# Attention, FFN, selective state-space scan and mixture of experts, fused

A Trainium2 kernel in raw Bass, and a series of changes to it. Each change is traced through the code, then its result is given.

The kernel keeps the residual `X` in SBUF and runs four stages over 1024 tokens: attention, an FFN, a selective scan and a mixture of experts with a shared expert. Each engine has its own instruction stream, and semaphores with explicit counts order all of them. In the scan, 16 steps of four states each pass from `spread` on the tensor engine to `dBu` and the scan on the vector engine, to `Ch` on the Pool engine, and back to `sum_states`, which accumulates a batch in banks 6 and 7. The scalar engine computes `dA`, copies `Csb`, and stores each finished batch into `ys`, raising `a_ys`. Buffers of two slots are recycled by counts that start with a credit of 4.

## The inputs

The reference program's inputs, by name, type and shape:

~~~text
x: float32 [4, 256, 256]
ctx_1024: float32 [4, 256, 128]
L0_xattn_Wq: float32 [128, 128]
L0_xattn_bq: float32 [128]
L0_xattn_Wk: float32 [128, 128]
L0_xattn_bk: float32 [128]
L0_ffn_W0: float32 [1024, 256]
L0_ffn_bias0: float32 [1024]
L0_ffn_W1: float32 [256, 1024]
L0_ffn_bias1: float32 [256]
L1_xattn_in_proj_w: float32 [256, 128]
L1_xattn_conv_w: float32 [256, 1, 4]
L1_xattn_conv_b: float32 [256]
L1_xattn_x_proj_w: float32 [40, 256]
L1_xattn_dt_proj_w: float32 [256, 8]
L1_xattn_dt_proj_b: float32 [256]
L1_xattn_A_log: float32 [256, 16]
L1_xattn_D: float32 [256]
L1_ffn_gate_w: float32 [64, 256]
L1_ffn_gu_w: float32 [64, 128, 256]
L1_ffn_dp_w: float32 [64, 256, 64]
L1_ffn_sh_gate_w: float32 [64, 256]
L1_ffn_sh_up_w: float32 [64, 256]
L1_ffn_sh_down_w: float32 [256, 64]
L1_ffn_sh_gate1_w: float32 [1, 256]
~~~

## The kernel

This version passes the check below. Parts that the changes do not touch are left out, as marked.

~~~python
from contextlib import ExitStack
import concourse.bass as bass
from concourse import mybir
ALU = mybir.AluOpType
ACT = mybir.ActivationFunctionType
F32 = mybir.dt.float32
F32R = mybir.dt.float32r
F16 = mybir.dt.float16
AX_X = mybir.AxisListType.X
P = 128
B, L, D = 4, 256, 256
C = 128
T = B * L
NT = T // P
HALF = 512
F = 1024
FT = F // P
NS = 16
NG = 4
SPB = NS // NG
STEPS = B * SPB
R = 8
LO = 64
XROWS = LO + R + 2 * NS
NE, NI = 64, 64
NP = NE // 2
GW = NE + 1
EPS = 1e-5
LOWEST = -3.0e38
BQ, BK, B0, CW, CB, DB, AL, DD = 0, 1, 2, 10, 18, 20, 22, 54
NCOL = 56
def build(nc, x_in, ctx_in, wqk_in, cols_in, inproj_in, xproj_in, dtproj_in, w0_in, w1_in, b1_in,
          gate_in, experts_in, shared_in, shdown_in, wrow, out):
    with ExitStack() as stack:
        def sb(name, shape, dt, at=stack):
            return at.enter_context(nc.sbuf_tensor(name, shape, dt))
        def sem(name):
            return stack.enter_context(nc.semaphore(name))
        PS = stack.enter_context(nc.psum_tensor("PS", [P, 8, HALF], F32))
        X = sb("X", [P, NT, D], F32)
        XN = sb("XN", [P, NT, D], F32)
        cols = sb("cols", [P, NCOL + 1], F32)
        ident = sb("ident", [P, P], F32)
        ident16 = sb("ident16", [P, P], F16)
        stats = sb("stats", [P, NT, 6], F32)
        mv = sb("mv", [P, NT, 2], F32)
        std = sb("std", [P, NT], F32)
        rstd = sb("rstd", [P, NT], F32)
        silz = sb("silz", [P, NT, D], F32)
        ys = sb("ys", [P, NT, L], F32)
        XT = sb("XT", [P, 2, T], F32)
        gate = sb("gate", [P, 2, GW], F32)
# ... lines 53 to 67 left out
        dt = sb("dt", [P, 2, T], F32, early)
        dtu = sb("dtu", [P, 2, T], F32, early)
        attn = ExitStack()
        ctxT = sb("ctxT", [P, T], F32, attn)
        qT = sb("qT", [P, T], F32, attn)
        kT = sb("kT", [P, T], F32, attn)
        xpad = sb("xpad", [P, 2, B, L + 3], F32, attn)
        att = sb("att", [P, B, 2, L], F32, attn)
        attT = sb("attT", [P, B, 2, L], F32, attn)
        w0hi = sb("w0hi", [P, 2, F], F32R, attn)
        w0lo = sb("w0lo", [P, 2, F], F32R, attn)
        w1hi = sb("w1hi", [P, FT, D], F32R, attn)
        w1lo = sb("w1lo", [P, FT, D], F32R, attn)
        b1 = sb("b1", [P, D], F32, attn)
        XN16 = sb("XN16", [P, NT, D], F16, attn)
        XTr = sb("XTr", [P, 2, T], F32R, attn)
        hid16 = sb("hid16", [P, 4, HALF], F16, attn)
        hid = sb("hid", [P, FT, HALF], F32R, attn)
        e16 = sb("e16", [P, NT, D], F16, attn)
        negmx = sb("negmx", [P, B, 2], F32, attn)
        esum = sb("esum", [P, B, 2], F32, attn)
        rsum = sb("rsum", [P, B, 2], F32, attn)
        attn.close()
        scan = ExitStack()
        dA = sb("dA", [P, 2, 2, NG, L], F32, scan)
        dBu = sb("dBu", [P, 2, 2, NG, L], F32, scan)
        h = sb("h", [P, 2, 2, NG, L], F32, scan)
        Ch = sb("Ch", [P, 2, 2, NG, L], F32, scan)
        Csb = sb("Csb", [P, 2, NG, L], F32, scan)
        scan.close()
        moe = ExitStack()
        XThi = sb("XThi", [P, 2, T], F32R, moe)
        XTlo = sb("XTlo", [P, 2, T], F32R, moe)
        logit = sb("logit", [P, NT, GW], F32, moe)
        top = sb("top", [P, NT, 8], F32, moe)
        rest = sb("rest", [P, NT, NE], F32, moe)
        chosen = sb("chosen", [P, NT, NE], F32, moe)
# ... lines 105 to 143 left out
        (t_qk, a_qk, t_xin, a_xin, v_conv, a_u, t_xt, v_xt, t_en, v_mx, a_ex, v_att, t_attT, a_attT,
         t_xm, v_x1, t_xdbl, v_xd, v_dtlow, t_dt, a_e, v_r, v_dt, a_A, v_negA, v_w0, v_w1, t_x16, v_x16, t_up,
         a_gelu, v_hid, t_dn, v_x2, a_silz) = (sem(n) for n in (
             "t_qk a_qk t_xin a_xin v_conv a_u t_xt v_xt t_en v_mx a_ex v_att t_attT a_attT t_xm v_x1 "
             "t_xdbl v_xd v_dtlow t_dt a_e v_r v_dt a_A v_negA v_w0 v_w1 t_x16 v_x16 t_up a_gelu "
             "v_hid t_dn v_x2 a_silz").split())
        (t_B, t_C, a_C, a_dA, v_dBu, v_scan, g_Ch, t_ys, a_ys, v_gated, t_yT, v_x3, g_dA0) = (sem(n) for n in
# ... lines 151 to 156 left out
        CREDIT = 4
# ... lines 158 to 162 left out
        def _(sp):
# ... lines 164 to 179 left out
            with sp.Fori(1, NP // 2) as q:
                for i in range(2):
                    sp.wait_ge(g_gu, 2 * q - 1 + i)
                    sp.wait_ge(g_dp, 2 * q - 1 + i)
                    sp.dma_start(raw[i][:, :], experts_in[bass.ds(2 * q + i, 1)].rearrange("o p n -> (o p) n")).then_inc(d_raw[i], 16)
                    sp.wait_ge(t_wbc, 2 * (2 * q - 1 + i))
                    sp.dma_start(f32r(wr4[i][:, :]), wrow[bass.ds(4 * q + 2 * i, 2)].rearrange("e s t -> (e s) t")).then_inc(d_wr4[i], 16)
            for b in range(B):
                sp.wait_ge(v_x4, b + 1)
# ... lines 189 to 191 left out
        def _(pool):
            g = [0]
            def link(ins):
                g[0] += 1
                ins.then_inc(g_self, 1)
                pool.wait_ge(g_self, g[0])
# ... lines 198 to 207 left out
            nc.gpsimd.tensor_copy(sel[:, :, :], sel1[:, :].unsqueeze(2).broadcast_to([XROWS, 2 * NS, P])).then_inc(g_sel, 1)
            pool.wait_ge(v_x2, B)
            nc.gpsimd.memset(dA[:, :, :, :, 0:1], 0.0).then_inc(g_dA0, 1)
            pool.sem_inc(g_Ch, CREDIT)
            with pool.Fori(0, B) as b:
                for j in range(SPB):
                    for c in range(2):
                        pool.wait_ge(a_C, SPB * b + (j + 1))
                        pool.wait_ge(v_scan, 2 * SPB * b + (2 * j + c + 1 + CREDIT))
                        pool.wait_ge(t_ys, 2 * SPB * b + (2 * j + c + 1))
                        nc.gpsimd.tensor_tensor(Ch[:, j % 2, c], h[:, j % 2, c], Csb[:, j % 2],
                                                ALU.mult).then_inc(g_Ch, 1)
# ... lines 220 to 230 left out
            nc.gpsimd.tensor_tensor(shdlo[:, :], shdraw[:, :], f32r(shdhi[:, :]), ALU.subtract).then_inc(g_shw, 1)
            def split_gu(i, turn):
                pool.wait_ge(v_gu, turn + 1)
                nc.gpsimd.tensor_tensor(gulo[i][:, :, :, :].rearrange("p k g m -> p (k g m)"), raw[i][:, 0:4 * P],
                                        f32r(guhi[i][:, :, :, :]).rearrange("p k g m -> p (k g m)"), ALU.subtract).then_inc(g_gu, 1)
            def split_dp(i, turn):
                pool.wait_ge(v_dp, turn + 1)
                nc.gpsimd.tensor_tensor(dplo[i][:, :], raw[i][:, 4 * P:], f32r(dphi[i][:, :]), ALU.subtract).then_inc(g_dp, 1)
            def lo_of_act(m, k, first=False):
                pool.wait_ge(a_ahi, k + 1)
                if not first:
                    pool.wait_ge(t_down, k - 1)
                nc.gpsimd.tensor_tensor(alo[m][:, :], act2[m][:, :], f32r(ahi[m][:, :]), ALU.subtract).then_inc(g_alo, 1)
# ... lines 244 to 261 left out
        def _(act):
            a = [0]
            def link(ins):
                a[0] += 1
                ins.then_inc(a_self, 1)
                act.wait_ge(a_self, a[0])
# ... lines 268 to 271 left out
            def root(i):
                act.wait_ge(v_var[i], 1)
                nc.scalar.activation(std[:, :], mv[:, :, 1], ACT.Sqrt, bias=cols[:, NCOL:NCOL + 1]).then_inc(a_std[i], 1)
# ... lines 275 to 280 left out
            for i in range(4):
                act.wait_ge(t_xin, i + 1)
                nc.scalar.activation(xpad[:, i // 2, 2 * (i % 2):2 * (i % 2) + 2, 3:],
                                     PS[:, 4 + i].rearrange("p (b l) -> p b l", b=2), ACT.Copy).then_inc(a_xin, 1)
            act.wait_ge(v_eps, 1)
            root(0)
# ... lines 287 to 296 left out
            for b in range(B):
                act.wait_ge(t_attT, b + 1)
                nc.scalar.activation(attT[:, b].rearrange("p m l -> p (m l)"), PS[:, 2 + b % 2], ACT.Copy).then_inc(a_attT, 1)
            for c in range(2):
                act.wait_ge(v_r, c + 1)
                link(nc.scalar.activation(dtu[:, c], dt[:, c], ACT.Abs))
                nc.scalar.activation(dtu[:, c], dtu[:, c], ACT.Exp, scale=-1.0).then_inc(a_e, 1)
            act.wait_ge(a_e, 2)
            act.wait_ge(t_xm, B)
            for c in range(2):
                nc.scalar.activation(XT[:, c], dtu[:, c], ACT.Ln, bias=1.0).then_inc(a_e, 1)
            root(1)
            for k in range(2 * FT):
# ... lines 310 to 318 left out
            act.wait_ge(v_negA, 1)
            act.wait_ge(v_dt, 2)
            def step(b, j, y_of=None):
                act.wait_ge(t_C, SPB * b + (j + 1))
                act.wait_ge(g_Ch, 2 * SPB * b + (2 * j + 2))
                act.wait_ge(v_scan, 2 * SPB * b + (2 * j + 2))
                if y_of is not None:
                    act.wait_ge(t_ys, 2 * SPB * b + CREDIT)
                nc.scalar.activation(Csb[:, j % 2].rearrange("p n l -> p (n l)"),
                                     PS[:, 4:6].rearrange("p h t -> p (h t)"), ACT.Copy).then_inc(a_C, 1)
                if y_of is not None:
                    nc.scalar.activation(ys[:, bass.ds(2 * y_of, 2), :], PS[:, 6:8, 0:L], ACT.Copy).then_inc(a_ys, 1)
                for c in range(2):
                    for n in range(NG):
                        s = j * NG + n
                        ins = nc.scalar.activation(dA[:, j % 2, c, n, 1:], dt[:, c, bass.ds(b * L + 1, L - 1)], ACT.Exp,
                                                   scale=negA[:, c, s:s + 1])
                    ins.then_inc(a_dA, 1)
            for j in range(SPB):
                step(0, j)
            with act.Fori(1, B) as b:
                for j in range(SPB):
                    step(b, j, y_of=b - 1 if j == 1 else None)
            act.wait_ge(t_ys, 2 * STEPS + CREDIT)
            nc.scalar.activation(ys[:, 2 * B - 2:2 * B, :], PS[:, 6:8, 0:L], ACT.Copy).then_inc(a_ys, 1)
            root(3)
            for b in range(B):
                act.wait_ge(t_hT, b + 1)
                nc.scalar.activation(XT[:, :, b * L:(b + 1) * L], PS[:, 4 + b].rearrange("p (k l) -> p k l", k=2), ACT.Copy).then_inc(a_hT, 1)
            act.wait_ge(v_top, 1)
            for t in range(NT):
                nc.scalar.activation(pexp[:, t], logit[:, t, 0:NE], ACT.Exp, bias=nmax[:, t:t + 1]).then_inc(a_pexp, 1)
            nc.scalar.activation(sg[:, :], logit[:, :, NE], ACT.Exp, scale=-1.0).then_inc(a_pexp, 1)
            for m in range(2):
                act.wait_ge(t_sgT, m + 1)
                nc.scalar.activation(sgT[:, m * HALF:(m + 1) * HALF], PS[0:NI, 6 + m], ACT.Copy).then_inc(a_sgT, 1)
            def silu_and_hi(m, k, rows, first=False):
                act.wait_ge(t_gate, k + 1)
                if not first:
                    act.wait_ge(v_act1, k - 1)
                nc.scalar.activation(sil[m][0:rows, :], PS[0:rows, 4], ACT.Silu).then_inc(a_sil, 1)
                act.wait_ge(v_act2, k + 1)
                if not first:
                    act.wait_ge(t_down, k - 1)
                nc.scalar.activation(ahi[m][0:rows, :], act2[m][0:rows, :], ACT.Copy).then_inc(a_ahi, 1)
            for m in range(2):
                silu_and_hi(m, m, NI, first=True)
# ... lines 366 to 368 left out
            for i in range(4):
                act.wait_ge(t_down, 2 * NP + 2)
                nc.scalar.activation(moT[:, i // 2, (i % 2) * HALF:(i % 2 + 1) * HALF], PS[:, i], ACT.Copy).then_inc(a_mo, 1)
        @block.vector
        def _(dve):
            v = [0]
            def link(ins):
                v[0] += 1
                ins.then_inc(v_self, 1)
                dve.wait_ge(v_self, v[0])
            def moments(i):
                for t in range(NT):
                    last = nc.vector.bn_stats(stats[:, t], X[:, t])
                link(last)
                for t in range(NT):
                    last = nc.vector.bn_aggr(mv[:, t], stats[:, t])
                last.then_inc(v_var[i], 1)
            def normalise(i, dst):
                dve.wait_ge(a_std[i], 1)
                link(nc.vector.reciprocal(rstd[:, :], std[:, :]))
                for t in range(NT):
                    nc.vector.tensor_scalar(dst[:, t], X[:, t], mv[:, t, 0:1], rstd[:, t:t + 1],
                                            ALU.subtract, ALU.mult).then_inc(v_ln[i], 1)
# ... lines 392 to 395 left out
            for c in range(2):
                dve.wait_ge(a_xin, 2 * c + 2)
                acc = dt[:, c].rearrange("p (b l) -> p b l", b=B)
                link(nc.vector.tensor_scalar(acc, xpad[:, c, :, 0:L], cols[:, CW + 4 * c:CW + 4 * c + 1], None, ALU.mult))
                for k in range(1, 4):
                    ins = nc.vector.scalar_tensor_tensor(acc, xpad[:, c, :, k:k + L], cols[:, CW + 4 * c + k:CW + 4 * c + k + 1],
                                                         acc, ALU.mult, ALU.add)
                    if k < 3:
                        link(ins)
# ... lines 405 to 427 left out
            for b in range(B):
                dve.wait_ge(t_en, b + 1)
                link(nc.vector.reduce_max(negmx[:, b], PS[:, 4 + b].rearrange("p (m l) -> p m l", m=2), AX_X))
                nc.vector.tensor_scalar(negmx[:, b], negmx[:, b], -1.0, None, ALU.mult).then_inc(v_mx, 1)
            for b in range(B):
                dve.wait_ge(a_ex, 2 * b + 2)
                link(nc.vector.reciprocal(rsum[:, b], esum[:, b]))
                for m in range(2):
                    nc.vector.tensor_scalar(att[:, b, m], att[:, b, m], rsum[:, b, m:m + 1], None, ALU.mult).then_inc(v_att, 1)
            for m in range(2):
                dve.wait_ge(t_xdbl, m + 1)
# ... lines 439 to 442 left out
            dve.wait_ge(a_A, 1)
            nc.vector.tensor_scalar(negA[:, :, :], negA[:, :, :], -1.0, None, ALU.mult).then_inc(v_negA, 1)
            for b in range(B):
                dve.wait_ge(t_xm, b + 1)
                ins = nc.vector.tensor_tensor(X[:, 2 * b:2 * b + 2], PS[:, 4 + b % 2].rearrange("p (m l) -> p m l", m=2),
                                              X[:, 2 * b:2 * b + 2], ALU.add)
                ins.then_inc(v_x1, 1)
            dve.wait_ge(v_x1, B)
            moments(1)
            for c in range(2):
                dve.wait_ge(t_dt, c + 1)
                nc.vector.tensor_scalar(dt[:, c], PS[:, 6 * c:6 * c + 2].rearrange("p h t -> p (h t)"),
                                        cols[:, DB + c:DB + c + 1], None, ALU.add).then_inc(v_r, 1)
            normalise(1, XN16)
            for b in range(B):
                dve.wait_ge(t_x16, b + 1)
                nc.vector.tensor_copy(XTr[:, :, b * L:(b + 1) * L],
                                      PS[:, 4 + b, 0:L].bitcast(F16).rearrange("p (k l) -> p k l", k=2)).then_inc(v_x16, 1)
            for c in range(2):
                dve.wait_ge(a_e, 3 + c)
                e, ln = dtu[:, c], XT[:, c]
                link(nc.vector.scalar_tensor_tensor(dt[:, c], dt[:, c], 0.0, ln, ALU.max, ALU.add))
                link(nc.vector.tensor_scalar(ln, e, 1.0, -1.0, ALU.add, ALU.add))
                link(nc.vector.tensor_tensor(ln, e, ln, ALU.subtract))
                link(nc.vector.tensor_tensor(dt[:, c], dt[:, c], ln, ALU.add))
                nc.vector.tensor_tensor(dtu[:, c], dt[:, c], u[:, c], ALU.mult).then_inc(v_dt, 1)
            for hf in range(2):
                for f in range(FT):
                    k = hf * FT + f
                    dve.wait_ge(a_gelu, k + 1)
                    if hf:
                        dve.wait_ge(t_dn, 2)
                    nc.vector.tensor_copy(hid[:, f], hid16[:, k % 4]).then_inc(v_hid, 1)
                for i in range(2):
                    dve.wait_ge(t_dn, 2 * hf + i + 1)
                    t0 = 4 * hf + 2 * i
                    link(nc.vector.tensor_tensor(e16[:, t0:t0 + 2], PS[:, 4 + 2 * hf + i].rearrange("p (m l) -> p m l", m=2),
                                                 b1[:, :].unsqueeze(1).broadcast_to([P, 2, D]), ALU.add))
                    nc.vector.tensor_tensor(X[:, t0:t0 + 2], e16[:, t0:t0 + 2], X[:, t0:t0 + 2], ALU.add).then_inc(v_x2, 1)
            dve.wait_ge(v_x2, B)
            moments(2)
            normalise(2, XN)
            dve.sem_inc(v_scan, CREDIT)
            dve.sem_inc(v_dBu, CREDIT)
            dve.wait_ge(v_dt, 2)
            with dve.Fori(0, B) as b:
                for j in range(SPB):
                    dve.wait_ge(t_B, SPB * b + (j + 1))
                    for c in range(2):
                        nc.vector.tensor_tensor(dBu[:, j % 2, c], PS[:, 2 * (j % 2):2 * (j % 2) + 2].rearrange("p h (n l) -> p (h n) l", n=2),
                                                dtu[:, c, bass.ds(b * L, L)].unsqueeze(1).broadcast_to([P, NG, L]),
                                                ALU.mult).then_inc(v_dBu, 1)
                    for c in range(2):
                        dve.wait_ge(v_dBu, 2 * SPB * b + (2 * j + c + 1 + CREDIT))
                        dve.wait_ge(a_dA, 2 * SPB * b + (2 * j + c + 1))
                        dve.wait_ge(g_Ch, 2 * SPB * b + (2 * j + c + 1))
                        nc.vector.tensor_tensor_scan(h[:, j % 2, c].rearrange("p n l -> p (n l)"),
                                                     dA[:, j % 2, c].rearrange("p n l -> p (n l)"),
                                                     dBu[:, j % 2, c].rearrange("p n l -> p (n l)"),
                                                     0.0, ALU.mult, ALU.add).then_inc(v_scan, 1)
            dve.wait_ge(a_silz, 1)
            for b in range(B):
                dve.wait_ge(a_ys, b + 1)
                nc.vector.tensor_tensor(ys[:, 2 * b:2 * b + 2], ys[:, 2 * b:2 * b + 2], silz[:, 2 * b:2 * b + 2],
                                        ALU.mult).then_inc(v_gated, 1)
            for b in range(B):
                dve.wait_ge(t_yT, b + 1)
                nc.vector.tensor_tensor(X[:, 2 * b:2 * b + 2], PS[:, b].rearrange("p (m l) -> p m l", m=2),
                                        X[:, 2 * b:2 * b + 2], ALU.add).then_inc(v_x3, 1)
            dve.wait_ge(v_x3, B)
            moments(3)
            dve.wait_ge(d_sh, 32)
            nc.vector.tensor_copy(shhi[:, :, :, :].rearrange("p k g i -> p (k g i)"), shraw[:, :]).then_inc(v_shw, 1)
            nc.vector.tensor_copy(shdhi[:, :], shdraw[:, :]).then_inc(v_shw, 1)
            normalise(3, XN)
            for b in range(B):
                dve.wait_ge(a_hT, b + 1)
                tok = slice(b * L, (b + 1) * L)
                link(nc.vector.tensor_copy(XThi[:, :, tok], XT[:, :, tok]))
                nc.vector.tensor_tensor(XTlo[:, :, tok], XT[:, :, tok], f32r(XThi[:, :, tok]), ALU.subtract).then_inc(v_hT, 1)
            for m in range(2):
# ... lines 524 to 529 left out
            link(ins)
            nc.vector.tensor_scalar(nmax[:, :], top[:, :, 0], -1.0, None, ALU.mult).then_inc(v_top, 1)
            for t in range(NT):
                ins = nc.vector.match_replace(rest[:, t], top[:, t], logit[:, t, 0:NE], LOWEST)
# ... lines 534 to 539 left out
            for s in range(2):
                nc.vector.tensor_tensor(W2[:, :, s], chosen[:, :, :], wrec[:, :].unsqueeze(2).broadcast_to([P, NT, NE]),
                                        ALU.mult).then_inc(v_W, 1)
            link(nc.vector.tensor_scalar(sg[:, :], sg[:, :], 1.0, None, ALU.add))
            link(nc.vector.reciprocal(sg[:, :], sg[:, :]))
            nc.vector.tensor_copy(sgb[:, :, :], sg[:, :].unsqueeze(2).broadcast_to([P, NT, NI])).then_inc(v_sg, 1)
            for m in range(2):
# ... lines 547 to 549 left out
                nc.vector.tensor_tensor(Wst[NE:P, tok], PS[NE:P, 2 + m], f32r(Wst[NE:P, tok]), ALU.subtract).then_inc(v_WT, 1)
            def gu_hi(i, turn, rounds):
                dve.wait_ge(d_raw[i], 16 * rounds)
                if turn is not 0:
                    dve.wait_ge(t_up2, 2 * turn)
                nc.vector.tensor_copy(guhi[i][:, :, :, :].rearrange("p k g m -> p (k g m)"), raw[i][:, 0:4 * P]).then_inc(v_gu, 1)
            def dp_hi(i, turn):
                if turn is not 0:
                    dve.wait_ge(t_down, 2 * turn)
                nc.vector.tensor_copy(dphi[i][:, :], raw[i][:, 4 * P:]).then_inc(v_dp, 1)
            def activations(m, k, rows, first=False):
# ... lines 561 to 587 left out
            for b in range(B):
                dve.wait_ge(t_moT, b + 1)
                nc.vector.tensor_tensor(X[:, 2 * b:2 * b + 2], PS[:, 4 + b].rearrange("p (m l) -> p m l", m=2),
                                        X[:, 2 * b:2 * b + 2], ALU.add).then_inc(v_x4, 1)
        @block.tensor
        def _(pe):
            mm = nc.tensor.matmul
            def tok(m):
                return slice(m * HALF, (m + 1) * HALF)
# ... lines 597 to 625 left out
            for b in range(B):
                pe.wait_ge(v_att, 2 * b + 2)
                if b < 2:
                    pe.wait_ge(v_xt, b + 3)
                else:
                    pe.wait_ge(a_attT, b - 1)
                for n in range(2):
# ... lines 633 to 636 left out
            for c in range(2):
                if c:
                    pe.wait_ge(a_ex, 2 * B)
                for m in range(2):
                    pe.wait_ge(v_xd, 2 if c == 0 else m + 1)
                    ins = mm(PS[:, 6 * c + m], dtproj[:, c * P:(c + 1) * P], dtlow[:, tok(m)], start=True, stop=True)
                ins.then_inc(t_dt, 1)
            for b in range(B):
                pe.wait_ge(a_attT, b + 1)
                if b < 2:
                    pe.wait_ge(a_ex, 2 * b + 2)
                else:
                    pe.wait_ge(v_x1, b - 1)
                for m in range(2):
                    for n in range(2):
                        ins = mm(PS[:, 4 + b % 2, m * L:(m + 1) * L], XT[:, n, b * L + m * P:b * L + (m + 1) * P],
                                 attT[:, b, n], start=n == 0, stop=n == 1)
                ins.then_inc(t_xm, 1)
            pe.wait_ge(v_xp, 2)
            pe.wait_ge(v_r, 2)
            pe.wait_ge(v_x1, B)
            for b in range(B):
                pe.wait_ge(v_ln[1], 2 * b + 2)
                for k in range(2):
                    for m in range(2):
                        lo = k * L + m * P
                        ins = nc.tensor.transpose(PS[:, 4 + b, 0:L].bitcast(F16)[:, lo:lo + P],
                                                  XN16[:, 2 * b + m, k * P:(k + 1) * P], ident16[:, :])
                ins.then_inc(t_x16, 1)
            pe.wait_ge(v_x16, B)
            pe.wait_ge(v_w0, 1)
            pe.wait_ge(v_w1, 1)
            pe.wait_ge(a_attT, B)
            def ffn_up(k):
                hf, f = k // FT, k % FT
                if k >= 4:
                    pe.wait_ge(a_gelu, k - 3)
                for i, w in enumerate((w0hi, w0lo)):
                    for c in range(2):
                        ins = mm(PS[:, k % 4], w[:, c, f * P:(f + 1) * P], XTr[:, c, tok(hf)],
                                 start=i + c == 0, stop=i + c == 2)
                ins.then_inc(t_up, 1)
            def ffn_down(hf):
                pe.wait_ge(v_hid, FT * (hf + 1))
                for i in range(2):
                    for m in range(2):
                        for f in range(FT):
                            for s, w in enumerate((w1hi, w1lo)):
                                ins = mm(PS[:, 4 + 2 * hf + i, m * L:(m + 1) * L], hid[:, f, (2 * i + m) * P:(2 * i + m + 1) * P],
                                         w[:, f], start=f + s == 0, stop=f + s == FT)
                    ins.then_inc(t_dn, 1)
# ... lines 688 to 690 left out
            for k in range(FT + 4, 2 * FT):
                ffn_up(k)
            ffn_down(1)
            def spread(j, s, tok0, after_first):
                pe.wait_ge(v_dBu, 2 * s + 2)
                if after_first:
                    pe.wait_ge(a_C, s)
                for n in range(NG):
                    ins = mm(PS[:, 2 * (j % 2) + n // 2, (n % 2) * L:(n % 2 + 1) * L], sel[:, NG * j + n],
                             xd[:, bass.ds(tok0, L)], start=True, stop=True)
                ins.then_inc(t_B, 1)
                for n in range(NG):
                    ins = mm(PS[:, 4 + n // 2, (n % 2) * L:(n % 2 + 1) * L], sel[:, NS + NG * j + n],
                             xd[:, bass.ds(tok0, L)], start=True, stop=True)
                ins.then_inc(t_C, 1)
            def sum_states(b, j):
                for c in range(2):
                    if j == 0:
                        pe.wait_ge(a_ys, b)
                        mm(PS[:, 6 + c, 0:L], diagD[:, c], u[:, c, bass.ds(b * L, L)], start=True, stop=False)
                    pe.wait_ge(g_Ch, 2 * SPB * b + (2 * j + c + 1 + CREDIT))
                    for n in range(NG):
                        ins = mm(PS[:, 6 + c, 0:L], ident[:, :], Ch[:, j % 2, c, n], start=False,
                                 stop=j == SPB - 1 and n == NG - 1)
                    ins.then_inc(t_ys, 1)
            pe.sem_inc(t_ys, CREDIT)
            pe.wait_ge(g_sel, 1)
            pe.wait_ge(a_gelu, 2 * FT)
            pe.wait_ge(v_x2, B)
            spread(0, 0, 0, False)
            with pe.Fori(0, B - 1) as b:
                for j in range(SPB):
                    spread((j + 1) % SPB, SPB * b + (j + 1), b * L + L * ((j + 1) // SPB), True)
                    sum_states(b, j)
            for j in range(SPB):
                if j < SPB - 1:
                    spread(j + 1, SPB * (B - 1) + j + 1, (B - 1) * L, True)
                sum_states(B - 1, j)
            for b in range(B):
                pe.wait_ge(v_gated, b + 1)
                pe.wait_ge(v_dBu, 2 * STEPS + CREDIT)
                for m in range(2):
                    for c in range(2):
                        ins = nc.tensor.transpose(PS[:, b, m * L + c * P:m * L + (c + 1) * P],
                                                  ys[:, 2 * b + c, m * P:(m + 1) * P], ident[:, :])
                ins.then_inc(t_yT, 1)
            for b in range(B):
# ... lines 738 to 759 left out
            for t in range(NT):
                ins = nc.tensor.transpose(PS[0:NI, 6 + t // 4, (t % 4) * P:(t % 4 + 1) * P], sgb[:, t], ident[:, :])
                if t % 4 == 3:
                    ins.then_inc(t_sgT, 1)
            def three(out_ap, whi, wlo, xhi, xlo, first, last):
                n = len(xhi)
                for i in range(n):
                    mm(out_ap, whi[i], xhi[i], start=first and i == 0, stop=False)
                    mm(out_ap, whi[i], xlo[i], start=False, stop=False)
                    ins = mm(out_ap, wlo[i], xhi[i], start=False, stop=last and i == n - 1)
                return ins
            def gate_up(hi, lo, m, k, rows):
                xhi = [XThi[:, c, tok(m)] for c in range(2)]
                xlo = [XTlo[:, c, tok(m)] for c in range(2)]
                for g, (bank, signal) in enumerate(((4, t_gate), (5, t_up2))):
                    if k is not 0:
                        pe.wait_ge((a_sil, v_act1)[g], k)
                    three(PS[0:rows, bank], [hi[:, c, g] for c in range(2)], [lo[:, c, g] for c in range(2)],
                          xhi, xlo, True, True).then_inc(signal, 1)
            def pair_gate_up(i, m, k, turn, rounds):
                pe.wait_ge(g_gu, turn + 1)
                gate_up(guhi[i], gulo[i], m, k, P)
                pe.wait_ge(d_wr4[i], 16 * rounds)
                pe.wait_ge(v_act2, k)
                mm(PS[:, 6], sel4r[:, :], wr4[i][:, tok(m)], start=True, stop=True).then_inc(t_wbc, 1)
            def down(hi, lo, m, k, rows, first=False, last=False):
                pe.wait_ge(g_alo, k + 1)
                for t in range(2):
                    ins = three(PS[:, 2 * t + m], [hi[:, t * P:(t + 1) * P]], [lo[:, t * P:(t + 1) * P]],
                                [ahi[m][0:rows, :]], [alo[m][0:rows, :]], first, last)
                ins.then_inc(t_down, 1)
            def pair_down(i, m, k, turn, last=False):
                pe.wait_ge(g_dp, turn + 1)
                down(dphi[i], dplo[i], m, k, P, last=last)
            pe.wait_ge(g_shw, 2)
            pe.wait_ge(v_hT, B)
            pe.wait_ge(a_hT, B)
            gate_up(shhi, shlo, 0, 0, NI)
            gate_up(shhi, shlo, 1, 1, NI)
            pe.wait_ge(v_lg, 2)
            pe.wait_ge(v_WT, 2)
            pe.wait_ge(g_sel4, 1)
            pe.wait_ge(a_sgT, 2)
            down(shdhi, shdlo, 0, 0, NI, first=True)
            pair_gate_up(0, 0, 2, 0, 1)
            down(shdhi, shdlo, 1, 1, NI, first=True)
            def two_pairs(q, last=False):
                for i in range(2):
                    turn, k = 2 * q + i, 4 * q + (2 * i + 2)
                    pair_gate_up(i, 1, 4 * q + (2 * i + 3), turn, q + 1)
                    end = last and i == 1
                    pair_down(i, 0, k, turn, last=end)
                    if not end:
                        pair_gate_up(1 - i, 0, 4 * q + (2 * i + 4), 2 * q + (i + 1), q + (i + 1))
                    pair_down(i, 1, 4 * q + (2 * i + 3), turn, last=end)
            with pe.Fori(0, NP // 2 - 1) as q:
                two_pairs(q)
            two_pairs(NP // 2 - 1, last=True)
            pe.wait_ge(v_act2, 2 * NP + 2)
            for b in range(B):
                pe.wait_ge(a_mo, 4)
                for m in range(2):
                    for t in range(2):
                        ins = nc.tensor.transpose(PS[:, 4 + b, m * L + t * P:m * L + (t + 1) * P],
                                                  moT[:, t, (2 * b + m) * P:(2 * b + m + 1) * P], ident[:, :])
                ins.then_inc(t_moT, 1)
def kernel(x, ctx_1024, L0_xattn_Wq, L0_xattn_bq, L0_xattn_Wk, L0_xattn_bk, L0_ffn_W0, L0_ffn_bias0, L0_ffn_W1,
           L0_ffn_bias1, L1_xattn_in_proj_w, L1_xattn_conv_w, L1_xattn_conv_b, L1_xattn_x_proj_w, L1_xattn_dt_proj_w,
           L1_xattn_dt_proj_b, L1_xattn_A_log, L1_xattn_D, L1_ffn_gate_w, L1_ffn_gu_w, L1_ffn_dp_w,
           L1_ffn_sh_gate_w, L1_ffn_sh_up_w, L1_ffn_sh_down_w, L1_ffn_sh_gate1_w):
# ... lines 830 to 832 left out
    def ktiles(w):
        return w.T.reshape(-1, P, w.shape[0]).transpose(1, 0, 2)
    def per_partition(v):
        return v.reshape(-1, P, *v.shape[1:]).swapaxes(0, 1).reshape(P, -1)
# ... lines 837 to 857 left out
    for name, v in a.items():
        v = np.ascontiguousarray(v)
        arrays["in_" + name] = v
        args.append(nc.dram_tensor("in_" + name, v.shape, mybir.dt.from_np(v.dtype), kind="ExternalInput").ap())
    wrow = nc.dram_tensor("wrow", (NE, 2, T), F32, kind="Internal").ap()
    out = nc.dram_tensor("out_0", (T, D), F32, kind="ExternalOutput").ap()
# ... lines 864 to 867 left out
~~~

## The check

Each version is built for the chip and then run in the instruction-level simulator with its race detector on. The run must end, and the outputs must be finite and agree with the reference within bounds. A version can fail by a data race (a PSUM bank conflict among them), a semaphore race, a deadlock, NaN or inf, wrong values, a read of memory that it has not written, or a refusal by the build. The simulator fills memory that was never written with NaN and refuses most reads of bytes that still belong to an earlier tile.

## Change 1, to the kernel above

~~~diff
--- before.py
+++ after.py
@@ -706,7 +706,7 @@
             def sum_states(b, j):
                 for c in range(2):
                     if j == 0:
-                        pe.wait_ge(a_ys, b)
+                        pe.wait_ge(a_ys, b + 1)
                         mm(PS[:, 6 + c, 0:L], diagD[:, c], u[:, c, bass.ds(b * L, L)], start=True, stop=False)
                     pe.wait_ge(g_Ch, 2 * SPB * b + (2 * j + c + 1 + CREDIT))
                     for n in range(NG):
@@ -807,8 +807,8 @@
                 for i in range(2):
                     turn, k = 2 * q + i, 4 * q + (2 * i + 2)
                     pair_gate_up(i, 1, 4 * q + (2 * i + 3), turn, q + 1)
+                    pair_down(i, 0, k, turn)
                     end = last and i == 1
-                    pair_down(i, 0, k, turn, last=end)
                     if not end:
                         pair_gate_up(1 - i, 0, 4 * q + (2 * i + 4), 2 * q + (i + 1), q + (i + 1))
                     pair_down(i, 1, 4 * q + (2 * i + 3), turn, last=end)
~~~

The change raises by one the `a_ys` count that `sum_states` waits for, and calls `pair_down(i, 0, k, turn)` without `last`. Two things are to be checked: whether the final sums in banks 0 and 2 are complete and readable when `moT` is copied without that stop flag, and whether `a_ys` can reach `b + 1` before the first matmul of batch `b`.

`down` with `m` = 0 writes banks 0 and 2, and `moT` is copied after `t_down` 66, which counts two shared and 64 pair calls. All terms are then summed. The Trainium skill's page "PSUM — Partial Sum Buffer" says that the last-matmul flag has no observable effect on hardware, so a chip is not harmed. That copy lies in the expert stage, after the scan.

`a_ys` starts at 0, and its first increment is the copy of batch 0 in `step(1, 1)`, where `y_of` is 0. The tensor engine issues `spread(0, 0, 0, False)` and the `spread` of step 1, so `t_C` is 2. It then enters `sum_states(0, 0)` and waits for `a_ys` 1.

The scalar engine passes `step(0, 0)` and `step(0, 1)` on `t_C` 1 and 2 with the credits, then waits in `step(0, 2)` for `t_C` 3. The third increment comes from the `spread` after `sum_states(0, 0)`, and `step(1, 1)` comes after `step(0, 2)`. Each engine waits for the other, so the scan never reaches its third step.

Verdict: it deadlocks.

Result: the version deadlocked.

~~~text
DeadlockException: Deadlock detected!
simulate(): machine quiescent with 7 timeline(s) still parked — deadlock:
  Core 0: PE waits for ACT, ACT waits for PE.
  The program has branches, so an instruction said to be still to come may never run.
  Core 0: PE is stuck at I-1667 (RegisterAlu, just before kernel.py:710): a_ys (Sem176) is 0 and must be >= 1. ACT I-532 (Activation, kernel.py:330) would add 1, but comes 41 instructions after I-452, where ACT is stuck; 1 more instruction would add to it.
  Core 0: ACT is stuck at I-452 (EventSemaphore, just before kernel.py:327): t_C (Sem169) is 2 and must be >= 3. PE I-1662 (Matmult, kernel.py:703) adds 1 on each pass of its loop, and PE is stuck in that loop at I-1667; 6 more instructions would add to it.
[cut]
~~~

## Change 2, to the kernel above

~~~diff
--- before.py
+++ after.py
@@ -83,7 +83,7 @@
         XTr = sb("XTr", [P, 2, T], F32R, attn)
         hid16 = sb("hid16", [P, 4, HALF], F16, attn)
         hid = sb("hid", [P, FT, HALF], F32R, attn)
-        e16 = sb("e16", [P, NT, D], F16, attn)
+        e16 = sb("e16", [P, 2, D], F16, attn)
         negmx = sb("negmx", [P, B, 2], F32, attn)
         esum = sb("esum", [P, B, 2], F32, attn)
         rsum = sb("rsum", [P, B, 2], F32, attn)
@@ -476,9 +476,9 @@
                 for i in range(2):
                     dve.wait_ge(t_dn, 2 * hf + i + 1)
                     t0 = 4 * hf + 2 * i
-                    link(nc.vector.tensor_tensor(e16[:, t0:t0 + 2], PS[:, 4 + 2 * hf + i].rearrange("p (m l) -> p m l", m=2),
+                    link(nc.vector.tensor_tensor(e16[:, :, :], PS[:, 4 + 2 * hf + i].rearrange("p (m l) -> p m l", m=2),
                                                  b1[:, :].unsqueeze(1).broadcast_to([P, 2, D]), ALU.add))
-                    nc.vector.tensor_tensor(X[:, t0:t0 + 2], e16[:, t0:t0 + 2], X[:, t0:t0 + 2], ALU.add).then_inc(v_x2, 1)
+                    nc.vector.tensor_tensor(X[:, t0:t0 + 2], e16[:, :, :], X[:, t0:t0 + 2], ALU.add).then_inc(v_x2, 1)
             dve.wait_ge(v_x2, B)
             moments(2)
             normalise(2, XN)
@@ -807,8 +807,8 @@
                 for i in range(2):
                     turn, k = 2 * q + i, 4 * q + (2 * i + 2)
                     pair_gate_up(i, 1, 4 * q + (2 * i + 3), turn, q + 1)
+                    pair_down(i, 0, k, turn)
                     end = last and i == 1
-                    pair_down(i, 0, k, turn, last=end)
                     if not end:
                         pair_gate_up(1 - i, 0, 4 * q + (2 * i + 4), 2 * q + (i + 1), q + (i + 1))
                     pair_down(i, 1, 4 * q + (2 * i + 3), turn, last=end)
~~~

The change shrinks `e16` to two token tiles reused by every round of the FFN output, and calls `pair_down(i, 0, k, turn)` without `last`. Two things are to be checked: whether each round's addition into `X` has read `e16` before the next round overwrites it, and whether banks 0 and 2 hold complete, readable sums for `moT` without that stop flag.

`e16` is now 512 elements per partition, and every round writes all of them. `link` makes the vector engine wait for the write of `e16` before the addition into `X` reads it. That addition ends with `.then_inc(v_x2, 1)`, and the stream first waits for `v_x2` at `dve.wait_ge(v_x2, B)`, after all four rounds. Between the addition of round 0 and the write of round 1 stands only `dve.wait_ge(t_dn, 2 * hf + i + 1)`, for 2. `ffn_down(0)` raises that after waiting for `v_hid` 8, which says nothing of the addition. Issue order on the vector queue is not completion, so the second write of `e16` is unordered against the read still due from round 0. This is a race.

`pair_down(i, 0, k, turn)` leaves banks 0 and 2 without `stop`. After `t_down` 66 the sums are complete, and by the Trainium skill's page "PSUM — Partial Sum Buffer" the flag does nothing on hardware. The copy into `moT` follows the FFN by two stages, so the race on `e16` is met first.

Verdict: it fails with a data race.

Result: the version failed with a data race.

~~~text
RaceCondition: Single-core race (core 0)
WRITE(e16) without proper synchronization with prior op READ(e16) which is DVE instruction #129, but this WRITE is only synchronized with DVE instructions through #128.
Prior Instruction I-856 : DVE TensorTensor wait:S[v_self]>=31 out=[dt.float32@X_set:[[2048, 128], [1, 512]]] in=[dt.float16@e16_set:[[512, 128], [1, 512]], dt.float32@X_set:[[2048, 128], [1, 512]]] op=AluOpType.add  update:S[v_x2]++1
Current Instruction I-858 : DVE TensorTensor wait:S[t_dn]>=2 out=[dt.float16@e16_set:[[512, 128], [1, 512]]] in=[dt.float32@PS_set+2560:[[4096, 128], [1, 512]], dt.float32@b1_set:[[256, 128], [0, 2], [1, 256]]] op=AluOpType.add  update:S[v_self]++1
~~~

## Change 3, to the kernel above

~~~diff
--- before.py
+++ after.py
@@ -334,6 +334,7 @@
                         ins = nc.scalar.activation(dA[:, j % 2, c, n, 1:], dt[:, c, bass.ds(b * L + 1, L - 1)], ACT.Exp,
                                                    scale=negA[:, c, s:s + 1])
                     ins.then_inc(a_dA, 1)
+            act.sem_inc(a_ys, 1)
             for j in range(SPB):
                 step(0, j)
             with act.Fori(1, B) as b:
@@ -502,7 +503,7 @@
                                                      0.0, ALU.mult, ALU.add).then_inc(v_scan, 1)
             dve.wait_ge(a_silz, 1)
             for b in range(B):
-                dve.wait_ge(a_ys, b + 1)
+                dve.wait_ge(a_ys, b + 2)
                 nc.vector.tensor_tensor(ys[:, 2 * b:2 * b + 2], ys[:, 2 * b:2 * b + 2], silz[:, 2 * b:2 * b + 2],
                                         ALU.mult).then_inc(v_gated, 1)
             for b in range(B):
@@ -706,7 +707,7 @@
             def sum_states(b, j):
                 for c in range(2):
                     if j == 0:
-                        pe.wait_ge(a_ys, b)
+                        pe.wait_ge(a_ys, b + 1)
                         mm(PS[:, 6 + c, 0:L], diagD[:, c], u[:, c, bass.ds(b * L, L)], start=True, stop=False)
                     pe.wait_ge(g_Ch, 2 * SPB * b + (2 * j + c + 1 + CREDIT))
                     for n in range(NG):
~~~

The change has the scalar engine raise `a_ys` by one before its first `step`, and raises by one the `a_ys` counts awaited in `sum_states` and in the vector engine's gating loop. Two things are to be checked: whether the extra count arrives without depending on the first `sum_states`, and whether both waits still imply that the copy of the batch they need into `ys` has finished.

The scalar stream has `act.wait_ge(v_negA, 1)` and `act.wait_ge(v_dt, 2)`, then `act.sem_inc(a_ys, 1)`, then `step(0, 0)`. The vector engine raises both awaited semaphores before its scan loop. The tensor engine meets `sum_states(0, 0)` only after the `spread` of step 1, which waits for `a_C` 1, raised in `step(0, 0)` behind the extra increment. So `a_ys` is already 1 when the first `sum_states` asks for it. For later batches, the copy in `step(b, 1)` needs `t_C` 4b + 2, raised by the `spread` issued just before `sum_states(b, 0)`, and `t_ys` 8b + 4, raised by batch b - 1.

Each copy raises `a_ys` by its own `.then_inc(a_ys, 1)`, so the count is one plus the finished copies. `b + 1` in `sum_states` means `b` copies, through batch b - 1, before banks 6 and 7 are reopened. `dve.wait_ge(a_ys, b + 2)` means `b + 1` copies, through batch `b`, before its slots are multiplied. For `b` = 3 it asks for 5, and one plus four copies gives exactly 5.

Verdict: it passes the check.

Result: the version passed the check.

## Change 4, on top of change 3

~~~diff
--- before.py
+++ after.py
@@ -655,6 +655,7 @@
                 ins.then_inc(t_xm, 1)
             pe.wait_ge(v_xp, 2)
             pe.wait_ge(v_r, 2)
+            pe.wait_ge(a_e, 2)
             pe.wait_ge(v_x1, B)
             for b in range(B):
                 pe.wait_ge(v_ln[1], 2 * b + 2)
~~~

The change adds a tensor-engine wait for `a_e` to reach 2 before the `XN16` transposes. Two things are to be checked: whether both `Exp` activations that raise `a_e` can finish without anything the tensor engine issues after this wait, and whether the waits before the transposes together ensure that banks 4 to 7 have been read before they are overwritten.

`a_e` gains one from each `Exp` on `dtu[:, c]`, each issued after `act.wait_ge(v_r, c + 1)` and a linked `Abs`. Earlier in the scalar stream stand the `attT` copies; the tensor engine has already waited for `a_attT` up to 4 in its `t_xm` loop, so they are done. `v_r` is already 2, because `pe.wait_ge(v_r, 2)` stands directly before the new wait. The scalar wait `act.wait_ge(t_xm, B)` comes after both `Exp` activations. They therefore finish without any later tensor instruction, and `a_e` reaches 2.

The transposes write `PS[:, 4 + b, 0:L]`, banks 4 to 7. Banks 4 and 5 hold the `t_xm` products, read by the vector additions that raise `v_x1`; `pe.wait_ge(v_x1, B)` asks for all four. Banks 6 and 7 hold the `dtproj` product for `c` = 1, read by the `tensor_scalar` whose completion brings `v_r` to 2. Both reads precede the transposes. The `Exp` reads and writes `dtu` in SBUF, so the added wait removes none of this order.

Verdict: it passes the check.

Result: the version passed the check.
